# A change to a kernel

A Trainium2 kernel in raw Bass. Each change is traced through the code before it is run; then its result is given, and at the end why.

## The inputs

From the reference program:

~~~python
kernel_name = 'mk_conv_attn_hybrid_d4_conv_nhwc128_d0c0c3'
~~~

The reference program's inputs, by name, type and shape:

~~~text
x: float32 [4, 64, 64, 128]
L0_conv_w_in: float32 [128, 512]
L0_conv_conv_w: float32 [3, 3, 1, 256]
L0_conv_conv_b: float32 [256]
L0_conv_w_xproj: float32 [256, 40]
L0_conv_w_dt: float32 [8, 256]
L0_conv_b_dt: float32 [256]
L0_conv_A_log: float32 [256, 16]
L0_conv_D_param: float32 [256]
L0_conv_ln_w: float32 [256]
L0_conv_ln_b: float32 [256]
L0_conv_w_out: float32 [256, 128]
L1_conv_W_in: float32 [512, 128]
L1_conv_conv_w: float32 [256, 1, 3, 3]
L1_conv_conv_b: float32 [256]
L1_conv_x_proj_w: float32 [4, 40, 256]
L1_conv_dt_proj_w: float32 [4, 256, 8]
L1_conv_dt_proj_b: float32 [4, 256]
L1_conv_A_logs: float32 [1024, 16]
L1_conv_Ds: float32 [1024]
L1_conv_ln_w: float32 [256]
L1_conv_ln_b: float32 [256]
L1_conv_W_out: float32 [128, 256]
L2_attn_W1: float32 [256, 16]
L2_attn_b1: float32 [16]
L2_attn_w2: float32 [16, 1]
L2_attn_b2: float32 [1]
L2_ffn_gate_w: float32 [64, 128]
L2_ffn_gate_b: float32 [64]
L2_ffn_weight1: float32 [64, 129, 512]
L2_ffn_weight2: float32 [64, 513, 128]
L3_attn_Wq: float32 [128, 128]
L3_attn_bq: float32 [128]
L3_attn_Wk: float32 [128, 128]
L3_attn_bk: float32 [128]
L3_attn_Wv: float32 [128, 128]
L3_attn_bv: float32 [128]
L3_ffn_gate_w: float32 [64, 128]
L3_ffn_gate_b: float32 [64]
L3_ffn_weight1: float32 [64, 129, 512]
L3_ffn_weight2: float32 [64, 513, 128]
~~~

## The kernel

This version passes the check below. Parts that the changes do not touch are left out, as marked.

~~~python
import math
from contextlib import ExitStack
import concourse.bass as bass
from concourse import mybir
ALU = mybir.AluOpType
ACT = mybir.ActivationFunctionType
F32 = mybir.dt.float32
BF16 = mybir.dt.bfloat16
P = 128
L = 4096
W = 64
DI = 256
NS = 16
R = 8
T = 512
NCH = L // T
# ... lines 17 to 24 left out
HP = P // 2
NQ = NS // 2
NGR = DI // HP
A16, I8 = 16, 8
PASS = 2048
NT = 8
# ... lines 31 to 34 left out
def program(nc, t, res, cdram, out, batches):
    ctx = ExitStack()
    def sb(name, shape, dt=F32):
        return ctx.enter_context(nc.sbuf_tensor(name, shape, dt))
    with ctx:
        ps = ctx.enter_context(nc.psum_tensor("ps", [P, 8, T], F32))
        counting = []
        def sem(name, credit=True):
            s = ctx.enter_context(nc.semaphore(name))
            if credit:
                counting.append(s)
            return s
        ds = bass.ds
        ident = sb("ident", [P, P])
# ... lines 49 to 56 left out
        for n, kk in ((0, 1), (1, K)):
            lay.append(dict(
# ... lines 59 to 64 left out
        xT = sb("xT", [P, L])
        V = sb("V", [P, 2, L])
        ypad = sb("ypad", [P, 2, PW * PW])
        Y = ypad[:, :, 0:L]
        skip = ypad[:, :, L:L + 2 * P].rearrange("p d (h e) -> p d h e", h=2)
        dall = sb("dall", [P, 2])
        sizes = dict(D=NS * 4 * HP, Cs=NCS * T, delta=4 * T, wide=2 * NGR * T, tmp=2 * T, H=2 * NHS * T, G=2 * NGS * T, a=NA * T,
                     duT=4 * T, du=2 * T, cr=T, BTs=2 * 4 * NS, carry=K * TILES)
        arena = sb("arena", [P, sum(sizes.values())])
# ... lines 74 to 77 left out
        def region(name, words, skipped=0):
            return arena[:, starts[name] + skipped:starts[name] + skipped + words]
        def whole(name):
            return region(name, sizes[name])
        D = whole("D").rearrange("p (n j t) -> p n j t", n=NS, j=4)
# ... lines 83 to 86 left out
        tmp = whole("tmp").rearrange("p (h t) -> p h t", h=2)
        H = whole("H").rearrange("p (n t) -> p n t", t=T)
        G = whole("G").rearrange("p (n t) -> p n t", t=T)
        decay = whole("a").rearrange("p (n t) -> p n t", t=T)
        duT = whole("duT").rearrange("p (a j d) -> p a j d", a=2, j=4)
        du = whole("du").rearrange("p (h t) -> p h t", h=2)
        cr = whole("cr")
# ... lines 94 to 100 stand in the diff
        diag = region("a", 9 * P).rearrange("p (a t) -> p a t", a=9)
        acc = region("H", 4 * T).rearrange("p (b t) -> p b t", b=2)
        normed = whole("duT").rearrange("p (a h t) -> p a h t", a=2, h=2)
        w1f, w1g = sb("w1f", [P, P]), sb("w1g", [P, P])
# ... lines 105 to 111 stand in the diff
        tanh = [region("D", PASS, i * PASS) for i in range(8)]
        scores = whole("duT")
        scoresT = region("G", 4 * T)
# ... lines 115 to 123 left out
        moe = [dict(gw=in_g(E64), gb=in_g(1), b1=in_g(4, E64), b2=in_g(P)) for _ in range(2)]
# ... lines 125 to 129 left out
        s_const = sem("constants_made", False)
# ... lines 131 to 136 left out
        def scan_sem(name):
            s = sem(name, False)
            scan_sems.append(s)
# ... lines 140 to 160 left out
        l_mu, l_c, l_sq, l_var, l_rs, l_n = (sem("ln_mean"), sem("ln_centred"), sem("ln_squared"), sem("ln_var"),
                                             sem("ln_rstd"), sem("ln_done"))
# ... lines 163 to 172 stand in the diff
        c_tok_ps, c_w_ps, c_tok, c_w, c_mm, c_out = (sem("block_tokens_psum"), sem("block_weights_psum"), sem("block_tokens"),
                                                     sem("block_weights"), sem("block_pooled"), sem("pooled_copied"))
# ... lines 175 to 185 left out
        def settled(e):
            e.sem_inc(waits_taken, 1)
        def barrier(e, n):
            settled(e)
            e.drain().then_inc(bar, 1)
            e.wait_ge(bar, n * 5 + 5)
            settled(e)
# ... lines 193 to 206 left out
        class Step:
            def __init__(s, ly, it):
                s.ly, s.it = ly, it
                s.k, s.c = (it % K, it // K) if ly == 0 else (it // NCH, it % NCH)
                s.p = it // K if ly == 0 else it
                s.opens = it % K == 0 if ly == 0 else True
                s.back = s.k >= 2
                s.turn_b = ly == 1 and s.back
                s.nat = NCH - 1 - s.c if s.back else s.c
                s.last = s.c == NCH - 1
                s.kw = s.k if ly == 1 else 0
# ... lines 218 to 229 left out
        def built_count(ly, p, n):
            own = by_pool(ly, p, n)
            return sum(1 for x in range(p * NS + n + 1) if by_pool(ly, x // NS, x % NS) == own)
# ... lines 233 to 239 left out
        class Pe:
            def __init__(s, e):
                s.e = e
# ... lines 243 to 277 left out
            def inputs(s, ly, st, n):
# ... lines 279 to 289 left out
                for j in range(4):
                    for u in range(2):
                        g = 2 * h + u
                        for r in range(2):
                            at = 2 * HP * 2 * (1 - r) + HP * (3 - j) if st.turn_b else 2 * HP * 2 * r + HP * j
# ... lines 295 to 319 left out
            def run(s, ly):
                its = plan(ly)
                s.xproj(ly, its[0], 0)
                s.turn_b(its[0])
                s.dt(ly, its[0])
                s.turn_du(its[0], 1)
                s.inputs(ly, its[0], 0)
                if its[1].opens:
                    s.xproj(ly, its[1], 1)
                    s.turn_b(its[1])
                    s.dt(ly, its[1])
                for st in its:
                    nx = its[st.it + 1] if st.it + 1 < ITS else None
                    prep = coming(its, st, 2)
                    for n in range(NS):
                        if n + 1 < NS:
                            s.inputs(ly, st, n + 1)
                        elif nx:
                            s.inputs(ly, nx, 0)
                        if nx and n == 9:
                            s.turn_du(nx, nx.p + 1)
                        if prep and n == 11:
                            s.xproj(ly, prep, st.it + 2)
                        if prep and n == 12:
                            s.turn_b(prep)
                            s.dt(ly, prep)
                        if n >= 2:
                            s.ysum(ly, st, n - 2)
                        elif st.it:
                            s.ysum(ly, its[st.it - 1], n + NS - 2)
                s.ysum(ly, its[-1], NS - 2)
                s.ysum(ly, its[-1], NS - 1)
        class Act:
            def __init__(s, e):
                s.e = e
# ... lines 355 to 373 left out
            def abs_relu(s, ly, st):
                e, p = s.e, st.p
                for h in range(2):
                    bias = lay[ly]["dtb"][:, st.kw, h:h + 1]
# ... lines 378 to 384 left out
            def exp(s, st):
                e, p = s.e, st.p
                e.wait_ge(ar_done, 2 * p + 2)
                e.activation(tmp[:, :, :], tmp[:, :, :], ACT.Exp, scale=-1.0).then_inc(ex_done, 1)
# ... lines 389 to 417 left out
            def run(s, ly):
                its = plan(ly)
                s.copy_rows(its[0])
                s.copy_b(its[0])
                s.abs_relu(ly, its[0])
                s.exp(its[0])
                s.log(its[0])
                s.square(its[0], 0)
                for n in range(NS):
                    if not by_pool(ly, 0, n):
                        s.diagonal(ly, its[0], n)
                    if n == 3:
                        s.copy_du(its[0])
                        s.decays(ly, its[0], 0)
                        s.decays(ly, its[0], 1)
                if its[1].opens:
                    s.copy_rows(its[1])
                    s.copy_b(its[1])
                    s.abs_relu(ly, its[1])
                    s.exp(its[1])
                    s.log(its[1])
                    s.square(its[1], 1)
                for st in its:
                    nx = its[st.it + 1] if st.it + 1 < ITS else None
                    prep = coming(its, st, 2)
                    for n in range(NS):
                        if n + 2 < NS:
                            s.decays(ly, st, n + 2)
                        elif nx:
                            s.decays(ly, nx, n + 2 - NS)
                        if nx and n == 9:
                            s.copy_du(nx)
                        if prep and n == 11:
                            s.copy_rows(prep)
                        if prep and n == 12:
                            s.copy_b(prep)
                        if prep and n == 13:
                            s.abs_relu(ly, prep)
                        if prep and n == 14:
                            s.exp(prep)
                        if prep and n == 15:
                            s.log(prep)
                            s.square(prep, st.it + 2)
                        made = built(ly, its, st, n)
                        if made and not by_pool(ly, made[0].p, made[1]):
                            s.diagonal(ly, *made)
        class Dve:
            def __init__(s, e):
                s.e = e
# ... lines 467 to 474 left out
            def scan(s, ly, st, n, h):
# ... lines 476 to 484 left out
                first = zero[:, :]
                if st.c:
                    first = carry[:, st.k if ly == 0 else 0, 2 * n + h:2 * n + h + 1]
# ... lines 488 to 512 left out
            def run(s, ly):
                its = s.its = plan(ly)
                s.softplus_max(its[0])
                s.softplus_add(its[0])
                for st in its:
                    prep = coming(its, st, 1)
                    for n in range(NS):
                        s.scan(ly, st, n, 0)
                        if n:
                            s.keep_state(ly, st, n - 1)
                        elif st.it:
                            s.keep_state(ly, its[st.it - 1], NS - 1)
                        s.scan(ly, st, n, 1)
                        if st.it and n == 2:
                            s.keep_y(ly, its[st.it - 1])
                        if prep and n == 3:
                            s.softplus_max(prep)
                        if prep and n == 4:
                            s.softplus_add(prep)
                s.keep_y(ly, its[-1])
        class Pool:
            def __init__(s, e):
                s.e = e
# ... lines 536 to 580 left out
            def run(s, ly):
                its = plan(ly)
                s.small(its[0])
                s.diagonal(ly, its[0], 1)
                s.diagonal(ly, its[0], 3)
                s.inputs(ly, its[0])
                for n in range(5, NS, 2):
                    s.diagonal(ly, its[0], n)
                for st in its:
                    nx = its[st.it + 1] if st.it + 1 < ITS else None
                    prep = coming(its, st, 1)
                    if prep:
                        s.small(prep)
                    for n in range(NS):
                        s.weigh(st, n)
                        if nx and n == 3:
                            s.inputs(ly, nx)
                        made = built(ly, its, st, n)
                        if made and by_pool(ly, made[0].p, made[1]):
                            s.diagonal(ly, *made)
        class Sync:
            def __init__(s, e):
                s.e = e
# ... lines 604 to 628 left out
            def run(s, ly):
                its = plan(ly)
                s.send_c(ly, its[0])
                s.spread(ly, its[0])
                if its[1].opens:
                    s.send_c(ly, its[1])
                for st in its:
                    for q in range(NQ):
                        s.load_c(st, q)
                        if q == 5 and coming(its, st, 1):
                            s.spread(ly, coming(its, st, 1))
                    if coming(its, st, 2):
                        s.send_c(ly, coming(its, st, 2))
        def of(q, n, per):
            return q * per + (CR + n + 1)
# ... lines 644 to 649 left out
        def dve_front(e, ly, q):
# ... lines 651 to 678 left out
            for p in range(CP):
                last = min(2 * p + 2, NCH - 1)
# ... lines 681 to 728 left out
        def act_front(e, ly, q):
            w = lay[ly]
            e.wait_ge(gn_v, of(q, 2, 4))
            e.activation(gn[:, 6:7], gn[:, 4:5], ACT.Ln, bias=eps[:, 0:1]).then_inc(gn_a, 1)
            e.wait_ge(gn_a, of(q, 0, 2))
            e.activation(gn[:, 6:7], gn[:, 6:7], ACT.Exp, scale=-0.5).then_inc(gn_a, 1)
            e.wait_ge(border, of(q, 0, 1))
            for c in range(NCH):
                for h in range(2):
                    e.wait_ge(pr_done, of(q, 2 * c + h, 2 * NCH))
                    e.activation(padv[:, h, 1 + ROWS * c:1 + ROWS * c + ROWS, 1:1 + W],
                                 ps[:, 2 + 2 * (c % 2) + h, :].rearrange("p (a b) -> p a b", a=ROWS),
                                 ACT.Copy).then_inc(pad_done, 1)
            def silu(dst_h, row, rows, src, bias):
                if ly == 0:
                    e.activation(V[:, dst_h, row * W:(row + rows) * W], src, ACT.Silu, bias=bias).then_inc(silu_done, 1)
                else:
                    hg, wh = row // 16, row % 16
                    v = V[:, dst_h, hg * 1024:hg * 1024 + 1024].rearrange("p (g a b) -> p a g b", g=4, a=16)
                    e.activation(v[:, wh:wh + rows], src.rearrange("p (a g b) -> p a g b", a=rows, g=4),
                                 ACT.Silu, bias=bias).then_inc(silu_done, 1)
# ... lines 750 to 756 left out
        def dve_back(e, ly, q):
            for c in range(NCH):
                if c >= 2:
                    e.wait_ge(zp, of(q, 2 * (c - 2) + 1, 2 * NCH))
                e.tensor_scalar(xn[:, c % 2, :], xT[:, c * T:c * T + T], gn[:, 6:7], gn[:, 7:8],
                                ALU.mult, ALU.add).then_inc(zx, 1)
# ... lines 763 to 769 left out
            def norm(c):
# ... lines 771 to 773 left out
                for h in range(2):
                    e.tensor_tensor(yn[:, c % 2, h, :], yc[:, c % 2, h, :], H[:, c % 2, :], ALU.mult).then_inc(k_yn, 1)
            def gate(c):
                for h in range(2):
                    e.wait_ge(k_yl, of(q, 2 * c + h, 2 * NCH))
                e.tensor_tensor(yn[:, c % 2], yn[:, c % 2], V[:, :, c * T:c * T + T], ALU.mult).then_inc(k_yg, 1)
            def add(c):
                e.wait_ge(k_op, of(q, c, NCH))
                e.tensor_tensor(xT[:, c * T:c * T + T], xT[:, c * T:c * T + T], ps[:, 4 + c % 2, :], ALU.add).then_inc(k_res, 1)
# ... lines 783 to 829 left out
        def act_back(e, ly, q):
# ... lines 831 to 842 left out
            def rstd(c):
# ... lines 844 to 846 left out
                e.activation(H[:, 2 + c % 2, :], ps[:, 2 + c % 2, :], ACT.Ln, bias=eps[:, 0:1]).then_inc(k_rs, 1)
                e.wait_ge(k_rs, of(q, 2 * c, 2 * NCH))
                e.activation(H[:, c % 2, :], H[:, 2 + c % 2, :], ACT.Exp, scale=-0.5).then_inc(k_rs, 1)
            def affine(c):
                for h in range(2):
                    e.wait_ge(k_yn, of(q, 2 * c + h, 2 * NCH))
                    e.activation(normed[:, c % 2, h, :], normed[:, c % 2, h, :], ACT.Identity, scale=w["lw"][:, h:h + 1],
                                 bias=w["lb"][:, h:h + 1]).then_inc(k_yl, 1)
# ... lines 855 to 861 left out
        def ln_pe(e, q, src):
# ... lines 863 to 866 left out
            def var(c):
# ... lines 868 to 870 left out
                e.matmul(ps[:, 2 + c % 2, :], mean128[:, :].to_broadcast([P, P]), tmp[:, c % 2, :], start=True, stop=True).then_inc(l_var, 1)
# ... lines 872 to 876 left out
        def ln_act(e, q, dst):
            for i in range(NCH + 1):
                if i < NCH:
# ... lines 880 to 882 left out
                    e.activation(tmp[:, i % 2, :], dst(i), ACT.Square).then_inc(l_sq, 1)
                if i >= 1:
                    c = i - 1
                    e.wait_ge(l_var, of(q, c, NCH))
                    if c >= 2:
                        e.wait_ge(l_n, of(q, c - 2, NCH))
                    e.activation(H[:, 2 + c % 2, :], ps[:, 2 + c % 2, :], ACT.Ln, bias=eps[:, 0:1]).then_inc(l_rs, 1)
                    e.wait_ge(l_rs, of(q, 2 * c, 2 * NCH))
                    e.activation(H[:, c % 2, :], H[:, 2 + c % 2, :], ACT.Exp, scale=-0.5).then_inc(l_rs, 1)
        def ln_dve(e, q, src, dst):
            for i in range(NCH + 1):
# ... lines 894 to 896 left out
                if i >= 1:
                    c = i - 1
                    e.wait_ge(l_rs, of(q, 2 * c + 1, 2 * NCH))
# ... lines 900 to 941 stand in the diff
            ln_pe(e, b, cols(xT))
            for c in range(NCH):
                e.wait_ge(l_n, of(b, c, NCH))
# ... lines 945 to 951 left out
            for c in range(NCH):
                if c >= 2:
                    e.wait_ge(tk_rdy, of(b, c - 2, NCH))
                for i in range(4):
                    a = c * T + i * P
                    m = e.transpose(ps[:, c % 2, i * P:i * P + P], a_xn[:, a:a + P], ident[:, :])
                m.then_inc(tk_ps, 1)
# ... lines 959 to 1006 stand in the diff
                e.wait_ge(g_ps, of(b, c, NCH))
                e.activation(a_g[:, c * T:c * T + T], ps[:, 6 + c % 2, :], ACT.Identity, bias=b1c[:, :]).then_inc(g_rdy, 1)
            for c in range(NCH):
                e.wait_ge(tk_ps, of(b, c, NCH))
                e.activation(tok[:, 4 * c:4 * c + 4, 0:P], ps[:, c % 2, :].rearrange("p (a d) -> p a d", a=4),
                             ACT.Copy).then_inc(tk_rdy, 1)
            settled(e)
# ... lines 1014 to 1041 stand in the diff
            for c in range(NCH):
                e.wait_ge(f_ps, of(b, c, NCH))
                if c >= 2:
                    e.wait_ge(f_red, of(b, c - 2, NCH))
                e.tensor_tensor(sel[:, c % 2, :].rearrange("p (a s) -> p a s", s=I8),
                                ps[:, 4 + c % 2, :].rearrange("p (a s) -> p a s", s=I8),
                                own[:, :].rearrange("p (o s) -> p o s", o=1).to_broadcast([P, T // I8, I8]), ALU.mult).then_inc(f_mul, 1)
# ... lines 1049 to 1082 stand in the diff
        df = arena[:, starts["du"]:starts["du"] + 3 * T + 4 * E64]
        pooled = df[:, 0:4 * E64].rearrange("p (b e) -> p b e", b=4)
        group_in = df[:, 2 * P:4 * P].rearrange("p (u e m) -> p u e m", u=2, e=EG)
# ... lines 1086 to 1103 left out
        def steps(e, step):
            step((0, 0), None)
            settled(e)
            with e.Fori(0, NGRP // 2 - 1) as i:
# ... lines 1108 to 1111 left out
        class PeTail:
            def norm(s, e, q, b):
                ln_pe(e, q, cols(xT))
# ... lines 1115 to 1123 left out
            def pool(s, e, f):
                def turn(sb):
                    i = f * 32 + sb
                    e.wait_ge(c_tok, val(i) - 2)
                    for b in range(B):
                        m = e.transpose(ps[:, 4 + sb % 2, b * P:b * P + P], img(b)[:, sb * P:sb * P + P], ident[:, :])
                    m.then_inc(c_tok_ps, 1)
                    e.wait_ge(c_w, val(i) - 2)
                    for p in range((B + 1) // 2):
                        n = rows(p)
                        m = e.transpose(ps[:, 6 + sb % 2, p * P:p * P + n], logit[0:n, p, sb * P:sb * P + P], ident[0:n, 0:n])
                    m.then_inc(c_w_ps, 1)
                for sb in range(33):
                    if sb < 32:
                        turn(sb)
                    if sb == 0:
                        continue
# ... lines 1141 to 1148 left out
            def experts(s, e, f):
                def step(h, o):
# ... lines 1151 to 1178 left out
                    if o:
                        e.wait_ge(d_oc, val(j))
                        e.wait_ge(d_ot, val(j) - 2)
                        e.transpose(ps[:, 2 + v, 0:P], out_rows[:, v, :], ident[:, :]).then_inc(d_to, 1)
# ... lines 1183 to 1195 left out
            def attend(s, e, b):
                for c in range(NCH):
                    i = b * NCH + c
                    e.wait_ge(q_kv, val(i) - 2)
                    e.matmul(ps[:, 4 + c % 2, :], wk, cols(img(b))(c), start=True, stop=True)
                    e.matmul(ps[:, 6 + c % 2, :], wv, cols(img(b))(c), start=True, stop=True).then_inc(q_ps, 1)
                for c in range(NCH):
                    i = b * NCH + c
                    e.wait_ge(q_out, val(i) - 2)
                    e.matmul(ps[:, c % 2, :], wq, cols(img(b))(c), start=True, stop=True).then_inc(qq_ps, 1)
        class ActTail:
            def norm(s, e, q, b):
                ln_act(e, q, cols(img(b)))
            def logits(s, e, f):
                for b in range(B):
                    for c in range(NCH):
# ... lines 1212 to 1214 left out
                        e.activation(logit[a:a + E64, b // 2, c * T:c * T + T], ps[a:a + E64, c % 2, :], ACT.Identity,
                                     bias=moe[f]["gb"][a:a + E64, :]).then_inc(lg_rdy, 1)
# ... lines 1217 to 1223 left out
            def pool(s, e, f):
                for sb in range(32):
# ... lines 1226 to 1228 left out
                    e.activation(Cs[:, 2 + sb % 2, 0:E64 * B], ps[:, 6 + sb % 2, 0:E64 * B], ACT.Copy).then_inc(c_w, 1)
            def experts(s, e, f):
                settled(e)
                e.preload_act_table_set("gelu_and_others")
                def step(h, o):
                    if h:
# ... lines 1235 to 1238 left out
                        e.activation(hid_rows[:, u, :], ps[:, 4 + u, :], ACT.Copy).then_inc(d_raw, 1)
                    if o:
# ... lines 1241 to 1244 left out
                        e.activation(out_rows[:, v, :], ps[:, 6 + v, 0:P], ACT.Copy).then_inc(d_oc, 1)
# ... lines 1246 to 1256 left out
            def attend(s, e, b):
                for c in range(NCH):
                    e.wait_ge(q_ps, val(b * NCH + c))
                    e.wait_ge(q_kv, val(b * NCH + c) - 2)
                    e.activation(tmp[:, c % 2, :], ps[:, 6 + c % 2, :], ACT.Identity, bias=qkvb[:, 2:3]).then_inc(q_v, 1)
                e.wait_ge(q_sum, val(b, 2, 1))
                for c in range(NCH):
                    e.wait_ge(qq_ps, val(b * NCH + c))
                    if c >= 2:
                        e.wait_ge(q_add, val(b * NCH + c) - 2)
                    e.activation(tmp[:, c % 2, :], ps[:, c % 2, :], ACT.Identity, scale=kvs[:, NCH:NCH + 1],
                                 bias=kvs[:, NCH + 1:NCH + 2]).then_inc(q_out, 1)
        class DveTail:
# ... lines 1270 to 1273 left out
            def route(s, e, f):
                for p in range((B + 1) // 2):
# ... lines 1276 to 1289 left out
                    e.tensor_scalar(x, x, esum[0:n, p, 2:3], None, ALU.mult).then_inc(r_scaled, 1)
# ... lines 1291 to 1301 left out
            def experts(s, e, f):
                def step(h, o):
                    if h:
# ... lines 1305 to 1307 left out
                        e.tensor_copy(group_in[:, u, :, 0:B], pooled[:, 0:B, ds(EG * g, EG)].rearrange("p b e -> p e b")).then_inc(d_in, 1)
# ... lines 1309 to 1329 left out
            def attend(s, e, b):
                for c in range(NCH):
                    i = b * NCH + c
                    e.wait_ge(q_v, val(i))
                    v = tmp[:, c % 2, :]
                    e.scalar_tensor_tensor(v, ps[:, 4 + c % 2, :], qkvb[:, 1:2], v, ALU.add, ALU.mult,
                                           accum_out=kvs[:, c:c + 1]).then_inc(q_kv, 1)
                e.wait_ge(q_kv, val(b * NCH + NCH - 1))
                e.reduce_sum(kvs[:, NCH:NCH + 1], kvs[:, 0:NCH], axis=mybir.AxisListType.X).then_inc(q_sum, 1)
                e.wait_ge(q_sum, val(b, 2, 0))
                e.tensor_tensor(kvs[:, NCH + 1:NCH + 2], kvs[:, NCH:NCH + 1], qkvb[:, 0:1], ALU.mult).then_inc(q_sum, 1)
                for c in range(NCH):
                    e.wait_ge(q_out, val(b * NCH + c))
                    x = cols(xT)(c)
                    e.tensor_tensor(x, x, tmp[:, c % 2, :], ALU.add).then_inc(q_add, 1)
        class PoolTail:
# ... lines 1346 to 1350 left out
            def attend(s, e, b):
                pass
        class SyncTail(PoolTail):
            def experts(s, e, f):
                m = f + 2
                def load(g, u):
                    i = g + f * NGRP
                    e.wait_ge(d_h, val(i) - 2)
                    e.dma_start(slots[2 * u].rearrange("p (e h) -> p e h", e=EG),
                                t[f"u1_{m}"][ds(EG * g, EG), 0:P, :].rearrange("e d h -> d e h")).then_inc(d_w1[u], 16)
                    e.wait_ge(d_o, val(i) - 2)
                    e.dma_start(slots[2 * u + 1].rearrange("p (e h) -> p e h", e=EG),
                                t[f"u2_{m}"][ds(EG * g, EG), 0:HID, :].rearrange("e (p c) o -> p e (c o)", c=4)).then_inc(d_w2[u], 16)
# ... lines 1364 to 1406 left out
        def _(e):
            n = 0
            for ly, w in enumerate(lay):
# ... lines 1410 to 1418 left out
            with e.Fori(0, batches) as b:
                e.dma_start(xT[:], t["xT"][ds(b, 1)].rearrange("a p l -> (a p) l")).then_inc(s_x, 16)
                e.wait_ge(s_x, b * 16 + 16)
                settled(e)
                barrier(e, b * (NSTG + 2))
                for ly in range(2):
                    barrier(e, b * (NSTG + 2) + (1 + 3 * ly))
                    Sync(e).run(ly)
# ... lines 1427 to 1429 left out
                e.dma_start(res[ds(b, 1)].rearrange("a p l -> (a p) l"), xT[:]).then_inc(s_store, 16)
                e.wait_ge(s_store, b * 16 + 16)
                settled(e)
                barrier(e, b * (NSTG + 2) + (NSTG + 1))
            loads = [B * 16]
            def load(what, b):
                if what == "weights":
                    for dst, name in ((wq, "wq"), (wk, "wk"), (wv, "wv"), (qkvb, "qkvb")):
                        e.dma_start(dst, t[name]).then_inc(s_w, 16)
                    for m, w in zip((2, 3), moe):
                        for name in ("gw", "gb", "b1", "b2"):
                            e.dma_start(w[name], t[f"{name}_{m}"]).then_inc(s_w, 16)
                    e.wait_ge(s_w, 16 * (N_WEIGHTS + 12))
                else:
                    e.dma_start(xT[:], res[b]).then_inc(s_x, 16)
# ... lines 1445 to 1447 left out
            def store(dst, b):
                e.dma_start(dst[b], xT[:]).then_inc(s_store, 16)
# ... lines 1450 to 1453 left out
        def _(e):
            e.memset(ident[:], 0.0).then_inc(s_const, 1)
            e.memset(anti[:], 0.0).then_inc(s_const, 1)
            e.memset(group_mean[:], 0.25).then_inc(s_const, 1)
            e.memset(mean256[:], 1.0 / DI)
            e.memset(mean128[:], 1.0 / P)
# ... lines 1460 to 1466 stand in the diff
                e.nop().then_inc(s, CR)
            e.wait_ge(s_const, 6)
            e.affine_select(out=ident[:], in_=ident[:], compare_op=ALU.not_equal, fill=1.0, base=0,
                            pattern=[[-1, P]], channel_multiplier=1).then_inc(s_const, 1)
            e.affine_select(out=anti[:], in_=anti[:], compare_op=ALU.not_equal, fill=1.0, base=1 - HP,
                            pattern=[[1, HP]], channel_multiplier=1).then_inc(s_const, 1)
            gm = group_mean[:].rearrange("p (g m) -> p g m", m=4)
            e.affine_select(out=gm, in_=gm, compare_op=ALU.is_ge, fill=0.0, base=0,
# ... lines 1475 to 1483 stand in the diff
                            pattern=[[A16, I8]], channel_multiplier=-1).then_inc(s_const, 1)
            e.affine_select(out=gm, in_=gm, compare_op=ALU.is_ge, fill=0.0, base=3,
                            pattern=[[4, 32], [0, 4]], channel_multiplier=-1).then_inc(s_const, 1)
            x = Pool(e)
            with e.Fori(0, batches) as b:
                barrier(e, b * (NSTG + 2))
                for ly in range(2):
                    barrier(e, b * (NSTG + 2) + (1 + 3 * ly))
                    x.run(ly)
# ... lines 1493 to 1500 stand in the diff
        def _(e):
            e.wait_ge(s_w, 16 * N_WEIGHTS)
            for ly, w in enumerate(lay):
                e.tensor_scalar(w["na"][:], w["na"][:], 85.0, None, ALU.min).then_inc(s_aexp, 1)
                kk = w["kk"]
# ... lines 1506 to 1512 stand in the diff
            e.wait_ge(s_aexp, 6)
            e.tensor_tensor(dall[:, :], lay[0]["dsum"][:, 0, :], lay[0]["dsum"][:, 1, :], ALU.add)
            for ly, w in enumerate(lay):
                e.tensor_scalar(w["na"][:], w["na"][:], -1.0, None, ALU.mult).then_inc(s_aexp, 1)
            x = Dve(e)
            with e.Fori(0, batches) as b:
                barrier(e, b * (NSTG + 2))
                for ly in range(2):
                    dve_front(e, ly, b * 2 + ly)
                    barrier(e, b * (NSTG + 2) + (1 + 3 * ly))
                    x.run(ly)
# ... lines 1524 to 1531 left out
        def _(e):
            settled(e)
            e.preload_act_table_set("natural_log_exp_and_others")
            e.wait_ge(s_aexp, 4)
            for ly, w in enumerate(lay):
                e.activation(w["na"][:], w["na"][:], ACT.Exp).then_inc(s_aexp, 1)
            x = Act(e)
            with e.Fori(0, batches) as b:
                barrier(e, b * (NSTG + 2))
                for ly in range(2):
                    act_front(e, ly, b * 2 + ly)
                    settled(e)
                    e.preload_act_table_set("natural_log_exp_and_others")
                    barrier(e, b * (NSTG + 2) + (1 + 3 * ly))
                    x.run(ly)
# ... lines 1547 to 1551 left out
                settled(e)
# ... lines 1553 to 1556 left out
        def _(e):
            e.wait_ge(s_w, 16 * N_WEIGHTS)
            x = Pe(e)
            with e.Fori(0, batches) as b:
                barrier(e, b * (NSTG + 2))
                for ly in range(2):
                    pe_front(e, ly, b * 2 + ly)
                    barrier(e, b * (NSTG + 2) + (1 + 3 * ly))
                    x.run(ly)
# ... lines 1566 to 1632 left out
~~~

## The check

Each version is built for the chip and then run in the instruction-level simulator with its race detector on. The run must end, and the outputs must be finite and agree with the reference within bounds. A version can fail by a data race, a semaphore race, a deadlock, NaN or inf, wrong values, a read of memory that it has not written, or a refusal by the build. The simulator fills memory that was never written with NaN and refuses most reads of bytes that still belong to an earlier tile.

## Change 1, to the kernel above

~~~diff
--- before.py
+++ after.py
@@ -94,7 +94,6 @@
         BTs = whole("BTs").rearrange("p (a x) -> p a x", a=2)
         carry = whole("carry").rearrange("p (k x) -> p k x", k=K)
         f_bias = region("du", L // I8)
-        row_bias = sb("row_bias", [P, A16])
         stats = sb("stats", [P, NCH, 6])
         gn = sb("gn", [P, 8])
         xn = G[:, 0:2, :]
@@ -105,7 +104,6 @@
         b1c, w2c, b2c = sb("b1c", [P, 1]), sb("w2c", [P, 1]), sb("b2c", [P, 1])
         own = sb("own", [P, I8])
         w2pick = sb("w2pick", [P, 4, 32])
-        before = sb("before", [P, T + 3 * P], BF16)
         rden = sb("rden", [P, 2])
         a_xn, a_g = V[:, 0, :], V[:, 1, :]
         tok = ypad[:, 0, 0:32 * (P + 1)].rearrange("p (j d) -> p j d", j=32)
@@ -163,10 +161,16 @@
         f_ps, f_mul, f_red = sem("f_in_psum"), sem("f_masked"), sem("f_ready")
         g_ps, g_rdy = sem("g_in_psum"), sem("g_copied")
         tk_ps, tk_rdy = sem("tokens_in_psum"), sem("tokens_ready")
-        rb_done, th_done, sc_mm = sem("row_bias_ready"), sem("tanh_done"), sem("tanh_group_read")
-        e_done, m_done = sem("scores_exp"), sem("scores_masked")
-        t_ps, t_sb, o_mm, o_ps = sem("scores_turned"), sem("turned_copied"), sem("turned_read"), sem("attended")
-        den_s, att_s, at_ps, at_add = sem("denominator"), sem("attended_scaled"), sem("attended_turned"), sem("attended_added")
+        attn_sems = []
+        def attn_sem(name):
+            s = sem(name, False)
+            attn_sems.append(s)
+            return s
+        th_done, sc_mm = attn_sem("tanh_done"), attn_sem("tanh_group_read")
+        e_done, m_done = attn_sem("scores_exp"), attn_sem("scores_masked")
+        t_ps, t_sb, o_mm = attn_sem("scores_turned"), attn_sem("turned_copied"), attn_sem("turned_read")
+        den_s, att_s, at_ps, at_add = (attn_sem("denominator"), attn_sem("attended_scaled"), attn_sem("attended_turned"),
+                                       attn_sem("attended_added"))
         lg_ps, lg_rdy = sem("logits_in_psum"), sem("logits_ready")
         r_max, r_mark, r_neg, r_exp, r_inv, r_w, r_scaled = (sem("top8_found"), sem("top8_marked"), sem("minus_max"),
                                                              sem("logits_exp"), sem("inverse_sum"), sem("routed"), sem("weights_scaled"))
@@ -900,42 +904,24 @@
                     e.tensor_tensor(dst(c), dst(c), H[:, c % 2, :], ALU.mult).then_inc(l_n, 1)
         def cols(v):
             return lambda c: v[:, c * T:c * T + T]
-        JB = L // T
-        passes = [(J, off, min(PASS, J * T - off)) for J in range(1, JB + 1) for off in range(0, J * T, PASS)]
-        NP1 = [len([x for x in passes if x[0] == J]) for J in range(1, JB + 1)]
-        TOT_P = 4 * sum(NP1)
-        TOT_B = 4 * sum(J * 4 for J in range(1, JB + 1)) // 4
-        def walk(e, b, run):
-            np_, nb_ = 0, 0
-            for J in range(1, JB + 1):
-                mine = [x for x in passes if x[0] == J]
-                settled(e)
-                with e.Fori(0, 4) as r:
-                    p0 = b * TOT_P + (r * len(mine) + np_)
-                    b0 = b * TOT_B + (r * J + nb_)
-                    run(J, r, b * 32 + (r + 4 * (J - 1)), [(off, N, p0 + i, b0 + off // T) for i, (_, off, N) in enumerate(mine)])
-                np_ += 4 * len(mine)
-                nb_ += 4 * J
-        def walk_ahead(e, b, run, finish):
-            np_, nb_, prev = 0, 0, None
-            for J in range(1, JB + 1):
-                mine = [x for x in passes if x[0] == J]
-                def one(r, prev):
-                    p0 = b * TOT_P + (r * len(mine) + np_)
-                    b0 = b * TOT_B + (r * J + nb_)
-                    run(J, r, b * 32 + (r + 4 * (J - 1)), [(off, N, p0 + i, b0 + off // T) for i, (_, off, N) in enumerate(mine)], prev)
-                def before(r):
-                    _, off, N = mine[-1]
-                    return (J, b * 32 + (r + 4 * (J - 1)),
-                            (off, N, b * TOT_P + (r * len(mine) + (np_ + len(mine) - 1)), b * TOT_B + (r * J + (nb_ + off // T))))
-                one(0, prev)
-                settled(e)
-                with e.Fori(0, 3) as r:
-                    one(r + 1, before(r))
-                prev = before(3)
-                np_ += 4 * len(mine)
-                nb_ += 4 * J
-            finish(prev)
+        class Pass:
+            def __init__(s, blk, off, N, index, bank, last):
+                s.blk, s.row0, s.off, s.N, s.index, s.bank, s.last = blk, P * blk, off, N, index, bank, last
+                s.first = off == 0
+                s.banks = [(x, off // T + x, min(T, N - x * T)) for x in range(-(-N // T))]
+            def width(s, u, c):
+                return min(s.N, s.row0 + I8 * (4 * c + u) + I8 - s.off)
+        passes, banks = [], 0
+        for blk in range(L // P):
+            seen = P * (blk + 1)
+            half = seen if seen <= PASS else T * -(-seen // (2 * T))
+            for off in range(0, seen, half):
+                N = min(half, seen - off)
+                passes.append(Pass(blk, off, N, len(passes), banks, off + N == seen))
+                banks += len(passes[-1].banks)
+        def since(e, s, n):
+            if n > 0:
+                e.wait_ge(s, n)
         def val(i, per=1, n=0):
             return i * per + (CR + n + 1)
         def pe_attn(e, b):
@@ -959,48 +945,46 @@
             e.wait_ge(tk_rdy, of(b, NCH - 1, NCH))
             e.wait_ge(f_red, of(b, NCH - 1, NCH))
             e.wait_ge(g_rdy, of(b, NCH - 1, NCH))
-            def block_(J, r, blk, mine, prev):
-                for i, (off, N, p, bank) in enumerate(mine):
-                    if i:
-                        prev = (J, blk, mine[i - 1])
-                    e.wait_ge(e_done, val(p) - 1)
-                    for u in range(4):
-                        e.wait_ge(th_done, val(p, 16, 4 * u + 3))
-                        for x in range(N // T):
-                            for c in range(4):
-                                m = e.matmul(ps[32 * c:32 * c + 32, x, :], w2pick[:, u, :],
-                                             tanh[(4 * u + c) % NT][:, x * T:x * T + T], start=(u == 0), stop=(u == 3))
-                        m.then_inc(sc_mm, 1)
-                        if prev and u == 1:
-                            attend(*prev)
-                        if prev and u == 2 and i == 0:
-                            turn_out(prev[1])
-            def attend(J, blk, last):
-                off, N, p, bank = last
-                e.wait_ge(m_done, val(p))
-                for x in range(N // T + 1):
-                    if x < N // T:
-                        e.wait_ge(t_sb, val(bank + x) - (2 if off + x else 1))
-                        for y in range(4):
-                            a = x * T + y * P
-                            m = e.transpose(ps[:, 4 + (off // T + x) % 2, y * P:y * P + P], scores[:, a:a + P], ident[:, :])
-                        m.then_inc(t_ps, 1)
-                    if x >= 1:
-                        z = off // T + x - 1
-                        e.wait_ge(t_sb, val(bank + x - 1))
+            def attend(a):
+                e.wait_ge(m_done, a.index + 1)
+                n = len(a.banks)
+                for i in range(n + 1):
+                    if i < n:
+                        x, z, m = a.banks[i]
+                        since(e, t_sb, a.bank + x - (1 if z else 0))
+                        for y in range(m // P):
+                            at = x * T + y * P
+                            t = e.transpose(ps[:, 4 + z % 2, y * P:y * P + P], scores[:, at:at + P], ident[:, :])
+                        t.then_inc(t_ps, 1)
+                    if i >= 1:
+                        x, z, m = a.banks[i - 1]
+                        e.wait_ge(t_sb, a.bank + x + 1)
                         if z == 0:
-                            e.wait_ge(att_s, val(blk) - 1)
-                        for y in range(4):
-                            m = e.matmul(ps[:, 6, 0:P + 1], scoresT[:, (z % 4) * T + y * P:(z % 4) * T + y * P + P],
-                                         tok[:, 4 * z + y, :], start=(z == 0 and y == 0), stop=(z == J - 1 and y == 3))
-                        m.then_inc(o_mm, 1)
+                            since(e, att_s, a.blk)
+                        for y in range(m // P):
+                            o = e.matmul(ps[:, 6, 0:P + 1], scoresT[:, (z % 4) * T + y * P:(z % 4) * T + y * P + P],
+                                         tok[:, 4 * z + y, :], start=(z == 0 and y == 0), stop=(4 * z + y == a.blk))
+                        o.then_inc(o_mm, 1)
             def turn_out(blk):
-                e.wait_ge(att_s, val(blk))
+                e.wait_ge(att_s, blk + 1)
                 e.transpose(ps[:, 7, 0:P], att, ident[:, :]).then_inc(at_ps, 1)
-            def finish(prev):
-                attend(*prev)
-                turn_out(prev[1])
-            walk_ahead(e, b, block_, finish)
+            prev = None
+            for a in passes:
+                since(e, e_done, a.index)
+                for u in range(4):
+                    e.wait_ge(th_done, 16 * a.index + 4 * u + 4)
+                    for x, z, n in a.banks:
+                        for c in range(4):
+                            m = e.matmul(ps[32 * c:32 * c + 32, x, 0:n], w2pick[:, u, :],
+                                         tanh[(4 * u + c) % NT][:, x * T:x * T + n], start=(u == 0), stop=(u == 3))
+                    m.then_inc(sc_mm, 1)
+                    if prev and u == 1:
+                        attend(prev)
+                    if prev and prev.last and u == 2:
+                        turn_out(prev.blk)
+                prev = a
+            attend(prev)
+            turn_out(prev.blk)
         def act_attn(e, b):
             ln_act(e, b, cols(a_xn))
             for c in range(NCH):
@@ -1014,28 +998,23 @@
             e.preload_act_table_set("exp_and_others")
             e.wait_ge(g_rdy, of(b, NCH - 1, NCH))
             e.wait_ge(f_red, of(b, NCH - 1, NCH))
-            def block_(J, r, blk, mine, prev):
-                if prev:
-                    e.wait_ge(th_done, val(prev[2][2], 16, 15))
-                e.activation(row_bias[:, :], f_bias[:, ds(r * A16 + (J - 1) * 64, A16)], ACT.Copy).then_inc(rb_done, 1)
-                e.wait_ge(rb_done, val(blk))
-                for i, (off, N, p, bank) in enumerate(mine):
-                    if i:
-                        prev = (J, blk, mine[i - 1])
-                    for u in range(4):
-                        e.wait_ge(sc_mm, val(p, 4, u) - 2)
-                        for c in range(4):
-                            e.activation(tanh[(4 * u + c) % NT][:, 0:N], a_g[:, off:off + N], ACT.Tanh,
-                                         bias=row_bias[:, 4 * c + u:4 * c + u + 1]).then_inc(th_done, 1)
-                        if prev and u == 0:
-                            exp(prev)
-            def exp(prev):
-                off, N, p, bank = prev[2]
-                e.wait_ge(sc_mm, val(p, 4, 3))
-                e.wait_ge(t_ps, val(bank) - 1)
-                e.activation(scores[:, 0:N], ps[:, 0:N // T, :].rearrange("p a t -> p (a t)"), ACT.Exp,
+            def exp(a):
+                e.wait_ge(sc_mm, 4 * a.index + 4)
+                since(e, t_ps, a.bank)
+                e.activation(scores[:, 0:a.N], ps[:, 0:4, :].rearrange("p a t -> p (a t)")[:, 0:a.N], ACT.Exp,
                              bias=b2c[:, :]).then_inc(e_done, 1)
-            walk_ahead(e, b, block_, exp)
+            prev = None
+            for a in passes:
+                for u in range(4):
+                    since(e, sc_mm, 4 * a.index + u - 1)
+                    for c in range(4):
+                        n, f = a.width(u, c), A16 * a.blk + 4 * c + u
+                        e.activation(tanh[(4 * u + c) % NT][:, 0:n], a_g[:, a.off:a.off + n], ACT.Tanh,
+                                     bias=f_bias[:, f:f + 1]).then_inc(th_done, 1)
+                    if prev and u == 0:
+                        exp(prev)
+                prev = a
+            exp(prev)
         def dve_attn(e, b):
             ln_dve(e, b, cols(xT), cols(a_xn))
             e.memset(tok[:, :, P:P + 1], 1.0)
@@ -1049,34 +1028,32 @@
                 e.wait_ge(f_mul, of(b, c, NCH))
                 e.reduce_sum(f_bias[:, c * (T // I8):(c + 1) * (T // I8)], sel[:, c % 2, :].rearrange("p (a s) -> p a s", s=I8),
                              axis=mybir.AxisListType.X).then_inc(f_red, 1)
-            def block_(J, r, blk, mine):
-                for i, (off, N, p, bank) in enumerate(mine):
-                    for x in range(N // T):
-                        e.wait_ge(t_ps, val(bank + x))
-                        e.wait_ge(o_mm, val(bank + x) - 4)
-                        y = off // T + x
-                        e.tensor_copy(scoresT[:, (y % 4) * T:(y % 4) * T + T], ps[:, 4 + y % 2, :]).then_inc(t_sb, 1)
-                e.wait_ge(o_mm, val(mine[-1][3] + (mine[-1][1] // T - 1)))
-                e.wait_ge(at_add, val(blk) - 1)
+            for a in passes:
+                for x, z, n in a.banks:
+                    e.wait_ge(t_ps, a.bank + x + 1)
+                    since(e, o_mm, a.bank + x - 3)
+                    e.tensor_copy(scoresT[:, (z % 4) * T:(z % 4) * T + n], ps[:, 4 + z % 2, 0:n]).then_inc(t_sb, 1)
+                if not a.last:
+                    continue
+                e.wait_ge(o_mm, a.bank + len(a.banks))
+                since(e, at_add, a.blk)
                 e.tensor_scalar(rden[:, 0:1], ps[:, 6, P:P + 1], 1e-10, None, ALU.add).then_inc(den_s, 1)
-                e.wait_ge(den_s, val(blk, 2, 0))
+                e.wait_ge(den_s, 2 * a.blk + 1)
                 e.reciprocal(rden[:, 1:2], rden[:, 0:1]).then_inc(den_s, 1)
-                e.wait_ge(den_s, val(blk, 2, 1))
+                e.wait_ge(den_s, 2 * a.blk + 2)
                 e.tensor_scalar(att, ps[:, 6, 0:P], rden[:, 1:2], None, ALU.mult).then_inc(att_s, 1)
-                e.wait_ge(at_ps, val(blk))
-                xb = xT[:, ds(r * P + (J - 1) * T, P)]
+                e.wait_ge(at_ps, a.blk + 1)
+                xb = xT[:, a.row0:a.row0 + P]
                 e.tensor_tensor(xb, xb, ps[:, 7, 0:P], ALU.add).then_inc(at_add, 1)
-            walk(e, b, block_)
-        def pool_attn(e, b):
-            def block_(J, r, blk, mine):
-                for i, (off, N, p, bank) in enumerate(mine):
-                    e.wait_ge(e_done, val(p))
-                    if i == len(mine) - 1:
-                        d = scores[:, N - T:N]
-                        e.tensor_tensor(d, d, before[:, ds(3 * P - r * P, T)], ALU.mult).then_inc(m_done, 1)
-                    else:
-                        e.nop().then_inc(m_done, 1)
-            walk(e, b, block_)
+        def pool_attn(e):
+            for a in passes:
+                e.wait_ge(e_done, a.index + 1)
+                if a.last:
+                    d = scores[:, a.N - P:a.N]
+                    e.affine_select(out=d, in_=d, compare_op=ALU.is_gt, fill=0.0, base=0,
+                                    pattern=[[-1, P]], channel_multiplier=1).then_inc(m_done, 1)
+                else:
+                    e.nop().then_inc(m_done, 1)
         B = batches
         logit = Y
         work = xT[:, :]
@@ -1460,7 +1437,6 @@
             e.memset(zero[:], 0.0)
             e.memset(eps[:, 0:1], 1e-5).then_inc(s_const, 1)
             e.memset(eps[:, 1:2], 1e-10).then_inc(s_const, 1)
-            e.memset(before[:], 1.0)
             e.memset(own[:], 1.0)
             e.memset(w2pick[:], 0.0).then_inc(s_const, 1)
             for s in counting:
@@ -1475,9 +1451,7 @@
                             pattern=[[-4, 32], [0, 4]], channel_multiplier=1).then_inc(s_const, 1)
             e.affine_select(out=own[:], in_=own[:], compare_op=ALU.is_ge, fill=0.0, base=0,
                             pattern=[[-A16, I8]], channel_multiplier=1).then_inc(s_const, 1)
-            e.affine_select(out=before[:], in_=before[:], compare_op=ALU.is_gt, fill=0.0, base=3 * P,
-                            pattern=[[-1, T + 3 * P]], channel_multiplier=1).then_inc(s_const, 1)
-            e.wait_ge(s_const, 11)
+            e.wait_ge(s_const, 10)
             e.affine_select(out=anti[:], in_=anti[:], compare_op=ALU.not_equal, fill=1.0, base=1 - P,
                             pattern=[[1, HP]], channel_multiplier=1).then_inc(s_const, 1)
             e.affine_select(out=own[:], in_=own[:], compare_op=ALU.is_ge, fill=0.0, base=A16 - 1,
@@ -1493,8 +1467,9 @@
                     barrier(e, b * (NSTG + 2) + (2 + 3 * ly))
                     e.sem_clear(range(scan_sems[0].num, scan_sems[-1].num + 1))
                     barrier(e, b * (NSTG + 2) + (3 + 3 * ly))
-                pool_attn(e, b)
+                pool_attn(e)
                 barrier(e, b * (NSTG + 2) + NSTG)
+                e.sem_clear(range(attn_sems[0].num, attn_sems[-1].num + 1))
                 barrier(e, b * (NSTG + 2) + (NSTG + 1))
             tail(e, PoolTail(), lambda *a: None, lambda *a: None)
         @block.vector
@@ -1506,7 +1481,7 @@
                 for d in range(2):
                     i = e.tensor_tensor(w["dsum"][:, d, :], w["dd"][:, d % kk, :], w["dd"][:, (d + 2) % kk, :], ALU.add)
                 i.then_inc(s_aexp, 1)
-            e.wait_ge(s_const, 14)
+            e.wait_ge(s_const, 13)
             e.tensor_tensor(pair[:, :], ident[:, 0:HP], ident[:, HP:P], ALU.add)
             for u in range(4):
                 e.tensor_scalar(w2pick[:, u, 8 * u:8 * u + 8], own[:, :], w2c[:, :], None, ALU.mult)
~~~

### Trace

1. Hunks in diff order.
 - `row_bias` and `before` are deleted from SBUF.
 - The attention semaphores move into `attn_sems`, made with `credit=False`; `rb_done` and `o_ps` disappear.
 - `walk`/`walk_ahead` are replaced by a static list `passes` of `Pass` objects plus `since`.
 - PE: scoring into PSUM banks 0 to 3, `attend` on 4, 5 and 6, `turn_out` on 7, with absolute semaphore values.
 - Act: tanh width is cut by `a.width(u, c)`, the bias comes from `f_bias`, and `exp` covers `a.N` columns.
 - DVE: partial copies and static `xT` slices.
 - Pool: `affine_select` on `scores` replaces the multiply.
 - Constants: `s_const` waits go 11 to 10 and 14 to 13. A `sem_clear` of the attention range follows barrier `NSTG`.

2. The pass table. blk 0: `seen`=128, one pass N=128, one bank of 128 columns. blk 15: 2048, one pass, 4 banks. blk 16: 2176, `half`=512·3=1536, passes (0,1536) and (1536,640); the second has banks (0,3,512),(1,4,128). blk 31: two passes of 2048. `off` is always a multiple of 512, so `off // T` is exact, and N never exceeds `PASS`. There are 16+32=48 passes. Only the last pass meets the diagonal, since a first pass of a pair ends at 1536 or 2048, at most `row0`.

3. Tanh width. Group 4c+u owns rows 8(4c+u) to 8(4c+u)+7, and PE places it at partitions 32c+8u+s, the same row. In blk 0 group 0 writes 8 columns; group 15 writes 128. PE still reads `x * T:x * T + n`, all 128. Is the excess harmful? In a last pass width is N-128+8(4c+u)+8, so unwritten columns are at or beyond every own row's diagonal. `w2pick[:, u, :]` starts from a zero memset and fills only columns 8u..8u+7, so a finite stale value adds zero to the other rows and reaches only masked cells of its own.

4. Who wrote those stale bytes? `tanh` spans 16384 words of the arena from `starts["D"]`: D (4096 words), then presumably Cs, delta, wide, tmp and H. The scan fills those before the attention; `starts`, `NCS` and `NHS` are left out, so full coverage cannot be counted here. Printed shapes make them working buffers of the scan, cycled over many steps, and barriers order their writers before PE. LN's writes of tmp and H in the attention itself are ordered by `f_red` and `g_rdy`. Nothing printed shows a word never written or a non-finite one.

5. Can the stale values survive as inf or NaN? The exponential of a masked cell may be arbitrary, but Pool overwrites it: `compare_op=ALU.is_gt, fill=0.0 ... pattern=[[-1, P]], channel_multiplier=1` keeps r-j>0. The old `before` slice at 3P-rP gives the same strict condition in the last block. A fill, unlike the old product, does not carry an inf on. An overflow would need a score above about 88 from scan data; the size of that data is not shown.

6. Tanh slots. Group g=4·index+u uses slots (4u+c)%8, shared with g-2. Act waits `sc_mm` ≥ g-1, meaning groups 0 to g-2 are finished. For g=2 the value is 1; for index 47, u=3, g=191, it is 190. PE waits `th_done` 16·index+4u+4, reaching 768 at the end. The bias wait removed with `row_bias` guarded only that buffer; `f_bias` is finished by DVE before `f_red`, which Act awaits.

7. PSUM 0 to 3. PE waits `e_done` ≥ index before pass index, so the prior exp has read. Act issues exp(prev) after only the u=0 tanhs, whose waits concern older groups, so no cycle forms. Exp reads N columns: whole banks plus a tail of n, exactly what the matmuls wrote. Each c is its own quadrant with its own start, as the Trainium skill's PSUM page asks for zero regions.

8. `attend`. For global bank g, z>0: PE waits `t_sb` ≥ g-1, so g-2, for z>1 the previous user of 4+z%2, is copied. At z=0 it waits for all g, which covers the parity reset at a new block. In blk 4 (g=4): wait 4, then z=1: wait 4. No same-bank access with DVE results. `scoresT` slot z%4: DVE waits `o_mm` ≥ g-3, covering g-4 inside a block. Does the slot reset across blocks escape, e.g. blk 0 to blk 1, both slot 0? DVE waits at the end of every block for `o_mm` ≥ `a.bank + len(a.banks)`, so it is covered.

9. Accumulation in bank 6: start at z=0,y=0, stop at 4z+y==blk; blk 16 stops at z=4,y=0. Across the two passes of one block nothing else writes bank 6. `since(e, att_s, a.blk)` keeps the next block off until bank 6 is read. DVE's order puts at_add of blk-1 before att_s of blk, so `turn_out` waiting `att_s` ≥ blk+1 protects bank 7.

10. Deadlock. At a block end DVE blocks on `at_ps`; PE gives it at u==2 of the next pass, after attend, needing only th_done of that pass. Act's exp(prev) needs `t_ps` ≥ prev.bank, produced by attend of the earlier pass at u==1. The end runs attend and turn_out outright. No cycle.

11. `scores`: exp waits for earlier transposes, those waited for m_done, that for Pool. The Pool nop cannot overtake an earlier select, because its `e_done` wait already implies the earlier attend. The in-place select is fp32 in SBUF, legal on Pool.

12. Semaphores. The eleven attention semaphores are made consecutively and carry no CR credit, matching values from 0. Every engine does `settled` and `drain` before barrier `NSTG`; the clear follows, then barrier `NSTG+1` precedes reuse. No printed tail line uses these names.

13. Constants: six counted memsets, four selects (ident, anti, gm, own) give 10; three more give 13. Both agree. Inside `attend` the name `t` is local and hides nothing used there.

14. Weighing: no ordering or count fault appears. The riskiest access is PE's read of tanh columns beyond `width`; barriers, the zero columns of `w2pick` and the filling select close it, leaving only unseen arena coverage and stale magnitude. A pass is forecast.

Verdict before the run: it passes the check (chance of passing: 77 in 100).

### Result

The version produced NaN or inf.

~~~text
NonfiniteError: dt.float32@ps_set:[[4096, 128], [1, 128]]_acted has 1 nonfinite elements, 0.006103515625%
~~~

## Trying a fix

The message names 128 partitions by 128 PSUM columns after an activation; one nonfinite element is 0.0061% of 16384. Only block 0 has `a.N` = 128, so this is likely its `exp`. The return line of `width` sets it off: group 0 writes 8 tanh columns and group 15 writes 128, but PE multiplies all 128. The rest still hold scan data or other leftovers, whose score can exceed about 88, and Exp overflows before Pool's fill. Step 5 raised that overflow without counting it. Blocks 1 to 15 each expose 128 further stale columns. A repair can put bounded values there before PE reads. Full-width tanh at u = 0 and 1 covers all eight slots without new semaphores; later cuts then leave only old tanh values.

~~~diff
--- before.py
+++ after.py
@@ -911,4 +911,6 @@
                 s.banks = [(x, off // T + x, min(T, N - x * T)) for x in range(-(-N // T))]
             def width(s, u, c):
+                if s.first and s.last and u < NT // 4:
+                    return s.N
                 return min(s.N, s.row0 + I8 * (4 * c + u) + I8 - s.off)
         passes, banks = [], 0
~~~

Blocks 0 to 15 fill slots 0 to 7 up to N, reaching 2048 columns, before u = 2 and 3 reuse them. Later passes stay within that range, so masked scores obey the same bound as valid ones. The wider writes follow the same `sc_mm`, `g_rdy` and `f_red` waits, and no count or space changes. The remaining risk is a later fault that the early stop in block 0 hid, in the new semaphore counts or the select. Chance of passing: 88 in 100.

The patched version passed the check.

The run confirms that the nonfinite element is gone and that nothing behind it fails the check; the patched version was not run on a chip. The patch cures the fault and adds no wait. It gives up the narrower tanh at u = 0 and 1 in blocks 0 to 15. The count of "128 further stale columns" is too high: in blocks 1 to 15 the narrowest tanh, that of group 0, already reaches 8 of the 128 new columns, so a slot exposes at most 120 of them. "The rest still hold scan data" rests on the left-out `starts`, so whose leftovers those columns held is not shown.

## Why change 1 failed

The deciding rule, that an activation output must be finite even where it is masked later, comes from the message. Before the change every tanh was written to full `N`, so the weights bounded each score.

On a chip (not run) the code points to no harm: columns at or past the width lie above each own row's diagonal, and `affine_select` with `fill=0.0` replaces them before the transpose.

The trace in hindsight. Step 5 met the cause and dropped it: "An overflow would need a score above about 88 from scan data; the size of that data is not shown." It rested on "A fill, unlike the old product, does not carry an inf on". That holds for the attended output, but the run shows that an inf in an intermediate activation also fails, so the activation's own output must be finite before Pool runs.

Step 14 repeats the slip by naming "the filling select" among what closes the risk, although it leaves the stale magnitude open. Step 3 assumed finite leftovers and step 4 found nothing printed against that, but finiteness bounds nothing: `tanh` limits a value to 1 only in columns it writes. Comparing `0:n` from `width` in Act with `0:n` from `a.banks` in PE, followed by `ACT.Exp`, showed an unbounded exponent before the run; only the actual values needed the inputs. The patched version removes that doubt by writing all eight slots to `N` before the cut widths reuse them. The slot order in step 6 and the PSUM order in step 7 hold, and the patched version relies on both.

To carry over. When a change narrows a producer's writes but leaves the consumer's read width, check that leftovers are bounded at every nonlinear step before the mask, not merely finite and masked later. Under this check an Exp that overflows in a cell due to be overwritten already fails.
